# A change to a kernel

A Trainium2 kernel in raw Bass. Each change is traced through the code before it is run; then its result is given, and at the end why.

## The inputs

From the reference program:

~~~python
kernel_name = 'mk_seq_postln_d1_jaxref_r8_e8b795'
~~~

The reference program's inputs, by name, type and shape:

~~~text
L0_attn_x: float32 [4, 1024, 128]
L0_attn_Wqa: float32 [128, 64]
L0_attn_Wqb: float32 [64, 128]
L0_attn_Wkva: float32 [128, 32]
L0_attn_Wkvb: float32 [32, 64]
L0_attn_Wout: float32 [128, 128]
L0_attn_bout: float32 [128]
L0_ffn_Wqkv: float32 [6, 128, 3072]
L0_ffn_q_scale: float32 [6, 64]
L0_ffn_k_scale: float32 [6, 64]
L0_ffn_Wo: float32 [6, 1024, 128]
L0_ffn_ln_g: float32 [6, 128]
L0_ffn_ln_b: float32 [6, 128]
L0_ffn_W1: float32 [6, 128, 682]
L0_ffn_b1: float32 [6, 682]
L0_ffn_W2: float32 [6, 341, 128]
L0_ffn_b2: float32 [6, 128]
~~~

## The kernel

This version passes the check below. Parts that the changes do not touch are left out, as marked.

~~~python
import concourse.bass as bass
from concourse import mybir
from contextlib import ExitStack
fp32 = mybir.dt.float32
bf16 = mybir.dt.bfloat16
i32 = mybir.dt.int32
ALU = mybir.AluOpType
ACT = mybir.ActivationFunctionType
AX = mybir.AxisListType
P = 128
BATCH, SEQ, DIM = 4, 1024, 128
MASKED = -1e30
DEPTH, HEADS, DH, WINDOW = 6, 16, 64, 32
INNER = HEADS * DH
FF = DIM * 4 * 2 // 3
FF_BLOCKS = [(0, 128), (128, 128), (256, FF - 256)]
QK_SCALE = 8.0
PAIR = 2 * P
POS = SEQ // PAIR
ROUNDS = DEPTH * BATCH
PAIRS = ROUNDS * POS
MAX_LAG = 3
HP = HEADS // 2
RSQRT_MAGIC = 0x5F3759DF
FLT_MAX = 3.4028235e38
SMALL = dict(g=0, b=1, b1a=2, b1g=5, b2=8)
N_SMALL = 9
class Ring:
    def __init__(self, stage_names):
        self.stage_names = stage_names
        self.full = len(stage_names)
        self.slots = {name: i % 3 for i, (name, _) in enumerate(stage_names)}
    def names_of_step(self, t):
        return [n for n, _ in self.stage_names] if isinstance(t, int) and MAX_LAG <= t < PAIRS else self.names(t)
    def last_in_bank(self, step, name):
        names, slot = self.names(step.t), self.slots[name]
        start, t = 0, step.t
        found = [i for i in range(names.index(name)) if self.slots[names[i]] == slot]
        while not found:
            t = t - 1
            if isinstance(t, int) and t < -1:
                return None
            names = self.names_of_step(t)
            start -= len(names)
            found = [start + i for i in range(len(names)) if self.slots[names[i]] == slot]
        return found[-1]
    def needed(self, step, name, after=None):
        places = [self.last_in_bank(step, name)]
        if after is not None:
            places.append(self.names(step.t).index(after))
        places = [p for p in places if p is not None]
        return self.before(step.t) + max(places) + 1 if places else None
    def names(self, t):
        return [s for s, lag in self.stage_names if not isinstance(t, int) or 0 <= t - lag < PAIRS]
    def before(self, t):
        if isinstance(t, int) and t < MAX_LAG:
            return sum(len(self.names(s)) for s in range(-1, t))
        if isinstance(t, int) and t > PAIRS:
            return self.before(t - 1) + len(self.names(t - 1))
        return self.full * (t - MAX_LAG) + self.before_full()
    def before_full(self):
        return sum(len(self.names(s)) for s in range(-1, MAX_LAG))
    def at(self, step, name):
        return self.slots[name], self.before(step.t) + self.names(step.t).index(name)
class Step:
    def __init__(self, layer, b, p):
        self.layer, self.b, self.p = layer, b, p
        self.f = BATCH * layer + b
        self.t = POS * self.f + p
    def pair(self, lag):
        return Pair(self, lag)
class Pair:
    def __init__(self, step, lag):
        self.step, self.lag = step, lag
        q = step.p - lag
        self.p = q % POS
        self.f = step.f + q // POS
        self.layer = step.layer + (step.b + q // POS) // BATCH
        self.n = step.t - lag
        self.par = self.p % 2
        self.k = 2 * self.f + self.p // 2
        self.exists = not isinstance(self.n, int) or 0 <= self.n < PAIRS
def dram_rows(region, f, row, count):
    return region[bass.ds(f, 1), row:row + count, :].rearrange("one t d -> (one t) d")
def local_layers(nc, x_dram, x1_dram, w):
    with ExitStack() as ctx:
        def sb(name, shape, dt=fp32):
            return ctx.enter_context(nc.sbuf_tensor(name, shape, dt))
        def sem(name):
            return ctx.enter_context(nc.semaphore(name))
        w_qkv = sb("w_qkv", [P, 3 * INNER])
        w_o = sb("w_o", [P, HP, DIM])
        w_1 = sb("w_1", [P, 2 * FF])
        w_2 = sb("w_2", [P, 3, DIM])
        small = sb("small", [P, N_SMALL])
        qk_row = sb("qk_row", [P, 4, DH])
        rotary = sb("rotary", [P, SEQ // P, 4, DH])
        table = sb("table", [P, SEQ // P, 2, 4, DH // 2])
        ident = sb("ident", [P, P])
        ident_b = sb("ident_b", [P, P], bf16)
        mask = sb("mask", [P, 2, 4, 2, 2 * WINDOW], bf16)
        xs = [sb(f"xs{i}", [P, 2, DIM]) for i in range(2)]
# ... lines 103 to 135 left out
        xnT = sb("xnT", [P, PAIR])
        gate = sb("gate", [P, 3, PAIR])
        bank_d = [ctx.enter_context(nc.psum_tensor(f"bank_d{i}", [P, 512], fp32)) for i in range(3)]
        scores = ctx.enter_context(nc.psum_tensor("scores", [P, HP, 2, 2 * WINDOW], fp32))
        bank_a = [ctx.enter_context(nc.psum_tensor(f"bank_a{i}", [P, 512], fp32)) for i in range(3)]
        chunks = [(a, kind, c) for a in range(2) for kind in "qk" for c in range(2)]
        chunks += [(a, "v", c) for a in range(2) for c in range(2)]
        qk_chunks, v_chunks = chunks[:8], chunks[8:]
        EARLY = 4
        early, late = [(x, -1) for x in qk_chunks[:EARLY]], [(x, 0) for x in qk_chunks[EARLY:]]
        v0, v1, v2, v3 = ((x, 0) for x in v_chunks)
        ring_d = Ring(late + [("aA", 3), ("aB", 3), ("y", 2)] + early + [("y2", 3)])
        ring_a = Ring([(f"qk{i}", 1) for i in range(8)]
                      + [v0, ("xn", 3), ("yT", 2), ("gA", 3), ("PT0", 1), ("PT1", 1), v1, ("gB", 3), v2,
                         ("PT2", 1), ("PT3", 1), v3, ("xT", -1)]
                      + [("O00", 1), ("O01", 1), ("O10", 1), ("O11", 1), ("y2T", 3)])
        constants_ready = sem("constants_ready")
        rotary_in = sem("rotary_in")
        zeros_ready = sem("zeros_ready")
        xs_in = [sem(f"xs_in{i}") for i in range(2)]
        xr_in = [sem(f"xr_in{i}") for i in range(2)]
        xs1_in = [sem(f"xs1_in{i}") for i in range(2)]
        v_back_in = [sem(f"v_back_in{i}") for i in range(2)]
        x1_out, x2_out = sem("x1_out"), sem("x2_out")
        wqk_in, wv_in, wo_in, wffn_in, qkrow_in = sem("wqk_in"), sem("wv_in"), sem("wo_in"), sem("wffn_in"), sem("qkrow_in")
        d_filled, d_free = sem("d_filled"), sem("d_free")
        a_filled, a_free = sem("a_filled"), sem("a_free")
        squared = sem("squared")
        var_ready = sem("var_ready")
        qk_ready = sem("qk_ready")
        table_ready = sem("table_ready")
        scores_ready, scores_used = sem("scores_ready"), sem("scores_used")
        exp_done, inv_ready, prob_ready = sem("exp_done"), sem("inv_ready"), sem("prob_ready")
        xn_ready = sem("xn_ready")
        v_link = sem("v_link")
        p_link = sem("p_link")
        INIT = 4
        block = ctx.enter_context(nc.Block())
        def rounds(eng, step_fn, last_fn=None):
            for b in range(BATCH):
                for p in range(POS):
                    step_fn(Step(0, b, p))
            with nc.Fori(1, DEPTH, engines=[eng.engine], hint_back_edge=True) as layer:
                for b in range(BATCH):
                    for p in range(POS):
                        step_fn(Step(layer, b, p))
            for t in range(PAIRS, PAIRS + MAX_LAG):
                step_fn(Step(DEPTH, 0, t - PAIRS))
        def prev(s):
            if s.p:
                return Step(s.layer, s.b, s.p - 1)
            return Step(s.layer, s.b - 1, POS - 1) if s.b else Step(s.layer - 1, BATCH - 1, POS - 1)
        def chunk_at(pair, i):
            s = pair.step
            if i < EARLY and pair.lag == 0:
                s = prev(s)
            return ring_d.at(s, chunks[i])
        def in_rounds(s):
            return not isinstance(s.t, int) or s.t < PAIRS
        def later(n, first=1):
            return not isinstance(n, int) or n >= first
        def runs(pair):
            return pair.exists
        @block.sync
        def _(sp):
            def load_w_qkv(layer, lo, hi, done):
                sp.dma_start(w_qkv[:, lo:hi], w["Wqkv"][bass.ds(layer, 1), :, lo:hi]
                             .rearrange("one k n -> (one k) n")).then_inc(done, 16)
            def load_qk_rows(layer):
                sp.dma_start(qk_row[:, :, :], w["qk_rows"][bass.ds(layer, 1), :]
                             .rearrange("one (r d) -> one r d", d=DH).to_broadcast([P, 4, DH])).then_inc(qkrow_in, 16)
            def load_wo(layer):
                sp.dma_start(w_o[:, :, :], w["Wo"][bass.ds(layer, 1), :, :]
                             .rearrange("one (c k) n -> k (one c) n", k=P)).then_inc(wo_in, 16)
            def load_ffn(layer):
                layer = bass.ds(layer, 1)
                sp.dma_start(w_1[:, :], w["W1"][layer, :, :].rearrange("one k n -> (one k) n")).then_inc(wffn_in, 16)
                sp.dma_start(w_2[:, 0:2, :], w["W2"][layer, 0:2 * P, :]
                             .rearrange("one (c k) n -> k (one c) n", k=P)).then_inc(wffn_in, 16)
                sp.dma_start(w_2[0:FF - 2 * P, 2, :], w["W2"][layer, 2 * P:FF, :]
                             .rearrange("one k n -> (one k) n")).then_inc(wffn_in, 16)
                sp.dma_start(small[:, :], w["small"][layer, :, :].rearrange("one k n -> (one k) n")).then_inc(wffn_in, 16)
            def load_shifted(dst, region, f, p, s):
                row = 1 + PAIR * p
                lo = dram_rows(region, f, row, PAIR).rearrange("(a t) d -> t a d", a=2)
                hi = dram_rows(region, f, row - 1, PAIR).rearrange("(a t) d -> t a d", a=2)
                sp.dma_start(dst[:, :, 0:DIM // 2], lo[:, :, 0:DIM // 2]).then_inc(s, 16)
                sp.dma_start(dst[:, :, DIM // 2:DIM], hi[:, :, DIM // 2:DIM]).then_inc(s, 16)
            def load_xs(pair):
                load_shifted(xs[pair.par], x_dram, pair.f, pair.p, xs_in[pair.par])
            sp.dma_start(rotary[:, :, :, :], w["rotary"]).then_inc(rotary_in, 16)
            load_xs(Step(0, 0, 0).pair(0))
            load_w_qkv(0, 0, 2 * INNER, wqk_in)
            load_qk_rows(0)
# ... lines 230 to 232 left out
            def step(s):
                new, now, back1, back2, back3 = (s.pair(lag) for lag in (-1, 0, 1, 2, 3))
                if not isinstance(s.t, int) or s.t > MAX_LAG:
                    sp.wait_ge(x2_out, 16 * (s.t - MAX_LAG))
                if runs(now):
                    load_xs(new)
                if runs(back2):
                    sp.dma_start(xr[back2.par][:, :, :], dram_rows(x_dram, back2.f, 1 + PAIR * back2.p, PAIR)
                                 .rearrange("(a t) d -> t a d", a=2)).then_inc(xr_in[back2.par], 16)
                if runs(now) and s.b == 0 and s.p == 0:
                    sp.wait_ge(table_ready, POS * (s.layer + 1))
                    load_qk_rows((s.layer + 1) % DEPTH)
                if runs(now) and s.b == BATCH - 1 and s.p == POS - 1:
                    sp.wait_ge(d_filled, chunk_at(now, 7)[1] + 1)
                    load_w_qkv((s.layer + 1) % DEPTH, 0, 2 * INNER, wqk_in)
                if runs(back2):
                    sp.wait_ge(d_free, ring_d.at(s, "y")[1] + 1)
# ... lines 250 to 255 left out
                    for lo, hi, r in ((0, DIM // 2, row), (DIM // 2, DIM, row - 1)):
                        sp.dma_start(xs1[back2.par][:, :, lo:hi], x1_dram[r:r + PAIR, lo:hi]
                                     .rearrange("(a t) d -> t a d", a=2)).then_inc(xs1_in[back2.par], 16)
                if runs(back2) and s.b == 0 and s.p == 1 and in_rounds(s):
                    load_wo(s.layer)
                if runs(now):
# ... lines 262 to 267 left out
                    sp.dma_start(dst[0:q, 0, :], old[P - q:P, 1, :]).then_inc(done, 16)
                    if s.b == BATCH - 1 and s.p == POS - 1:
                        load_w_qkv((s.layer + 1) % DEPTH, 2 * INNER, 3 * INNER, wv_in)
                if runs(back3):
                    sp.wait_ge(d_free, ring_d.at(s, "y2")[1] + 1)
                    sp.dma_start(dram_rows(x_dram, back3.f + BATCH, 1 + PAIR * back3.p, PAIR)
                                 .rearrange("(a t) d -> t a d", a=2), x2[back3.par][:, :, :]).then_inc(x2_out, 16)
                    if s.b == 0 and s.p == 2 and in_rounds(s):
                        load_ffn(s.layer)
            rounds(sp, step)
            sp.wait_ge(x2_out, 16 * PAIRS)
        @block.tensor
        def _(pe):
            def fill_d(s, name):
                needed = ring_d.needed(s, name)
                if needed is not None:
                    pe.wait_ge(d_free, needed)
                return bank_d[ring_d.slots[name]]
            def fill_a(s, name, after=None):
                needed = ring_a.needed(s, name, after)
                if needed is not None:
                    pe.wait_ge(a_free, needed)
                return bank_a[ring_a.slots[name]]
            def transpose_x(s):
                new = s.pair(-1)
                pe.wait_ge(xs_in[new.par], 32 * (new.k + 1))
                bank = fill_a(s, "xT")
                for a in range(2):
                    last = nc.tensor.transpose(bank[:, P * a:P * (a + 1)], xs[new.par][:, a, :], ident[:, :])
                last.then_inc(a_filled, 1)
            def project(s, i):
                a, kind, c = chunks[i]
                if i == 0:
                    if s.b == BATCH - 1 and s.p == POS - 1:
                        pe.wait_ge(wqk_in, 16 * (s.layer + 2))
                    pe.wait_ge(a_free, ring_a.at(s, "xT")[1] + 1)
                if i == 8 and s.b == 0 and s.p == 0:
                    pe.wait_ge(wv_in, 16 * (s.layer + 1))
                bank = (fill_d if i < 8 else fill_a)(s, chunks[i])
                col = INNER * "qkv".index(kind) + 512 * c
                nc.tensor.matmul(bank[:, :], xT[:, P * a:P * (a + 1)], w_qkv[:, col:col + 512],
                                 start=True, stop=True).then_inc(d_filled if i < 8 else a_filled, 1)
            def transpose_probs(s, pair, ph):
                pe.wait_ge(prob_ready, 2 * pair.n + ph + 1)
                for half in range(2):
                    i = 2 * ph + half
                    bank = fill_a(s, f"PT{i}")
                    for j in range(4):
                        hp = 4 * half + j
                        last = nc.tensor.transpose(
                            bank[:, P * j:P * (j + 1)],
                            prob[ph][:, 2 * hp:2 * hp + 2, :].rearrange("p u k -> p (u k)"), ident[:, :])
                    last.then_inc(a_filled, 1)
            def times_v(s, pair, half):
                if half == 0:
                    pe.wait_ge(v_back_in[pair.par], 48 * (pair.k + 1))
                banks = [fill_a(s, f"O{half}{u}", after="PT3") for u in range(2)]
                nc.tensor.matmul(banks[1][:, 0:2], ident_b[:, :], ident_b[:, 0:2], start=True, stop=True)
                for j in range(4):
                    hp = 4 * half + j
                    for a in range(2):
                        for ph in range(2):
                            src = (v if ph else v_back)[pair.par]
                            col = P * j + 64 * a + 32 * ph
                            for u in range(2):
                                for h2 in range(2):
                                    h = 2 * hp + h2
                                    last = nc.tensor.matmul(
                                        banks[u][64 * h2:64 * h2 + 64, col:col + 32],
                                        src[64 * u:64 * u + 64, a, DH * h:DH * (h + 1)],
                                        probT[ph][64 * u:64 * u + 64, hp, 32 * (2 * h2 + a):32 * (2 * h2 + a) + 32],
                                        start=True, stop=True)
                last.then_inc(a_filled, 2)
            def transpose_qk(s, pair, i):
                a, kind, half = i // 4, (i // 2) % 2, i % 2
                if i % 4 == 0:
                    pe.wait_ge(qk_ready, 2 * pair.n + a + 1)
                bank = fill_a(s, f"qk{i}")
                for j in range(4):
                    col = INNER * kind + P * (4 * half + j)
                    last = nc.tensor.transpose(bank[:, P * j:P * (j + 1)], qk_rot[:, a, col:col + P], ident[:, :])
                last.then_inc(a_filled, 1)
            def score(s, pair, ph, half):
                if half == 0:
                    pe.wait_ge(a_free, ring_a.at(s, "qk7")[1] + 1)
                    n = 2 * pair.n + ph
                    if later(n):
                        pe.wait_ge(scores_used, n)
                first = pair.p == 0 and ph == 0
                bank = scores[:, 4 * half:4 * half + 4, :, :]
                nc.tensor.matmul(bank, ident_b[:, :], mask[:, int(first), :, :, :], start=True, stop=False,
                                 skip_group_check=True)
                for hp in range(4 * half, 4 * half + 4):
                    for u in range(2):
                        for h2 in range(2):
                            for a in range(2):
                                win = 4 * a + 2 * u + ph
                                row = 32 * (2 * h2 + a)
                                last = nc.tensor.matmul(
                                    scores[row:row + 32, hp, u, :],
                                    qT[64 * h2:64 * h2 + 64, hp, 32 * win:32 * win + 32],
                                    kT[pair.par][64 * h2:64 * h2 + 64, hp, 32 * win:32 * win + 64],
                                    start=False, stop=True, skip_group_check=True)
                if half:
                    last.then_inc(scores_ready, 1)
            def times_wo(s):
                if s.b == 0 and s.p == 2 and in_rounds(s):
                    pe.wait_ge(wo_in, 16 * (s.layer + 1))
                pe.wait_ge(a_free, ring_a.at(prev(s), "O11")[1] + 1)
                bank = fill_a(s, "yT")
                for hp in range(HP):
                    last = nc.tensor.matmul(bank[:, 0:PAIR], w_o[:, hp, :], attnT[:, hp, :],
                                            start=(hp == 0), stop=(hp == HP - 1))
                last.then_inc(a_filled, 1)
            def transpose_pair(s, name, src):
                on_a = name == "xn"
                bank = (fill_a if on_a else fill_d)(s, name)
                for a in range(2):
                    last = nc.tensor.transpose(bank[:, P * a:P * (a + 1)], src(a), ident[:, :])
                last.then_inc(a_filled if on_a else d_filled, 1)
            def ffn_up(s, name):
                group = (0, 1) if name[1] == "A" else (2,)
                on_a, lo = (True, FF) if name[0] == "g" else (False, 0)
                bank = fill_a(s, name, after="xn") if on_a else fill_d(s, name)
                for k in group:
                    first, width = FF_BLOCKS[k]
                    col = PAIR * (k - group[0])
                    last = nc.tensor.matmul(bank[0:width, col:col + PAIR], w_1[:, lo + first:lo + first + width],
                                            xnT[:, :], start=True, stop=True)
                last.then_inc(a_filled if on_a else d_filled, 1)
            def ffn_down(s):
                pe.wait_ge(d_free, ring_d.at(s, "aB")[1] + 1)
                bank = fill_a(s, "y2T")
                for k, (first, width) in enumerate(FF_BLOCKS):
                    last = nc.tensor.matmul(bank[:, 0:PAIR], w_2[0:width, k, :], gate[0:width, k, :],
                                            start=(k == 0), stop=(k == 2))
                last.then_inc(a_filled, 1)
            pe.wait_ge(constants_ready, INIT)
            transpose_x(Step(-1, BATCH - 1, POS - 1))
            for i in range(EARLY):
                project(Step(-1, BATCH - 1, POS - 1), i)
            def step(s):
                now, back1, back2, back3 = (s.pair(lag) for lag in (0, 1, 2, 3))
                def project_now(*which):
                    if runs(now):
                        for i in which:
                            project(s, i)
                def project_next(i):
                    if s.pair(-1).exists:
                        project(s, i)
# ... lines 418 to 435 left out
                if runs(back3):
                    if s.b == 0 and s.p == 3:
                        pe.wait_ge(wffn_in, 64 * (s.layer + 1))
                    ffn_up(s, "gA")
# ... lines 440 to 471 left out
        def _(act):
            def filled(s, name):
                slot, n = ring_a.at(s, name)
                act.wait_ge(a_filled, n + 1)
                return bank_a[slot]
            def square(pair, i):
                if not runs(pair):
                    return
                slot, n = chunk_at(pair, i)
                act.wait_ge(d_filled, n + 1)
                j, c = divmod(i, 2)
                if j >= 2 or later(pair.n):
                    m = chunk_at(pair, 2 * j - 3)[1] if j >= 2 else chunk_at(pair.step.pair(pair.lag + 1), 2 * j + 5)[1]
                    act.wait_ge(d_free, m + 1)
                nc.scalar.activation(sq[j % 2][:, 8 * c:8 * c + 8, :], bank_d[slot][:, :].rearrange("p (h d) -> p h d", d=DH),
                                     ACT.Square).then_inc(squared, 1)
            def copy_v(s, i):
                now = s.pair(0)
                if not runs(now):
                    return
                a, _, c = chunks[i]
                bank = filled(s, chunks[i])
                if i == 8 and later(now.n):
                    act.wait_ge(v_back_in[1 - now.par], 48 * (prev(s).pair(0).k + 1))
                nc.scalar.activation(v[now.par][:, a, 512 * c:512 * (c + 1)], bank[:, :], ACT.Copy).then_inc(a_free, 1)
            def copy_x(s):
                bank = filled(s, "xT")
                nc.scalar.activation(xT[:, :], bank[:, 0:PAIR], ACT.Copy).then_inc(a_free, 1)
            def copy_qk(s, pair, i):
# ... lines 501 to 503 left out
                if kind == 0:
                    out = qT[:, hps, P * a:P * (a + 1)]
                else:
                    out = kT[pair.par][:, hps, WINDOW + P * a:WINDOW + P * (a + 1)]
                    if a == 1:
                        nxt = kT[1 - pair.par][:, hps, 0:WINDOW]
                        nc.scalar.activation(nxt, bank[:, :, P - WINDOW:P], ACT.Copy,
                                             scale=0.0 if pair.p == POS - 1 else 1.0)
                nc.scalar.activation(out, bank, ACT.Copy).then_inc(a_free, 1)
            def exponentials(pair, ph):
                act.wait_ge(scores_used, 2 * pair.n + ph + 1)
                nc.scalar.activation(prob[ph][:, :, :], prob[ph][:, :, :], ACT.Exp).then_inc(exp_done, 1)
            def copy_probs(s, ph):
                for half in range(2):
                    bank = filled(s, f"PT{2 * ph + half}")
                    nc.scalar.activation(probT[ph][:, 4 * half:4 * half + 4, :], bank[:, :].rearrange("p (j t) -> p j t", t=P),
                                         ACT.Copy).then_inc(a_free, 1)
            def copy_attnT(s, half, u):
                bank = filled(s, f"O{half}{u}")
                tokens = attnT[:, 4 * half:4 * half + 4, :].rearrange("p j (a u q) -> p j a u q", a=2, u=2)
                nc.scalar.activation(tokens[:, :, :, u, :], bank[:, :].rearrange("p (j a q) -> p j a q", j=4, a=2),
                                     ACT.Copy).then_inc(a_free, 1)
            def gates(s, part):
                bank = filled(s, "g" + part)
                group = (0, 1) if part == "A" else (2,)
                for k in group:
                    width = FF_BLOCKS[k][1]
                    last = nc.scalar.activation(gate[0:width, k, :], bank[0:width, PAIR * (k - group[0]):PAIR * (k - group[0] + 1)],
                                                ACT.Gelu, bias=small[0:width, SMALL["b1g"] + k:SMALL["b1g"] + k + 1])
                last.then_inc(a_free, 1)
            def step(s):
# ... lines 535 to 546 left out
                if runs(back3):
                    if s.b == 0 and s.p == 3:
                        act.wait_ge(wffn_in, 64 * (s.layer + 1))
                    bank = filled(s, "xn")
# ... lines 551 to 584 left out
            act.wait_ge(constants_ready, INIT)
            copy_x(Step(-1, BATCH - 1, POS - 1))
            for i in range(EARLY):
                square(Step(-1, BATCH - 1, POS - 1).pair(-1), i)
            rounds(act, step)
        @block.vector
        def _(dve):
            links = [0]
            def link(ins):
                links[0] += 1
                ins.then_inc(v_link, 1)
                dve.wait_ge(v_link, links[0])
            def filled(s, name):
                slot, n = ring_d.at(s, name)
                dve.wait_ge(d_filled, n + 1)
                return bank_d[slot]
            def softmax_shift(s, ph):
                if not runs(s.pair(1)):
                    return
                n = 2 * s.pair(1).n + ph
                dve.wait_ge(scores_ready, n + 1)
                sc = scores[:, :, :, :].rearrange("p h u k -> p (h u) k")
                link(nc.vector.tensor_reduce(row_max[:, ph, :], sc, AX.X, ALU.max))
                if later(n, 2):
                    dve.wait_ge(a_filled, ring_a.at(prev(s), f"PT{2 * ph + 1}")[1] + 1)
                nc.vector.tensor_tensor(prob[ph][:, :, :], sc,
                                        row_max[:, ph, :].unsqueeze(2).to_broadcast([P, HEADS, 2 * WINDOW]),
                                        ALU.subtract).then_inc(scores_used, 1)
            def softmax_sum(s, ph):
                if not runs(s.pair(1)):
                    return
                n = 2 * s.pair(1).n + ph
                dve.wait_ge(exp_done, n + 1)
                link(nc.vector.tensor_reduce(row_sum[:, ph, :], prob[ph][:, :, :], AX.X, ALU.add))
                nc.vector.reciprocal(inv_sum[:, ph, :], row_sum[:, ph, :]).then_inc(inv_ready, 1)
            def rotate(pair, i):
# ... lines 621 to 623 left out
                if i == 0:
                    dve.wait_ge(table_ready, POS * pair.layer + pair.p + 1)
                slot, n = chunk_at(pair, i)
                bank = bank_d[slot]
                t4 = table[:, 2 * pair.p + a, :, :, :]
                kq = "qk".index(kind)
                if i % 4 == 0 and (later(pair.n)):
                    dve.wait_ge(qk_ready, 2 * pair.n + a - 1)
                dve.wait_ge(squared, 8 * pair.n + i + 1)
# ... lines 633 to 640 left out
            def variances(s):
                back3 = s.pair(3)
                dve.wait_ge(xs1_in[back3.par], 32 * (back3.k + 1))
                if later(back3.n):
                    dve.wait_ge(xn_ready, back3.n)
                for a in range(2):
                    last = nc.vector.bn_stats(stats[:, a, :], xs1[back3.par][:, a, :])
                link(last)
                for a in range(2):
                    last = nc.vector.bn_aggr(mean_var[:, a, :], stats[:, a, :])
                last.then_inc(var_ready, 1)
            def hidden_units(s, part):
                group = (0, 1) if part == "A" else (2,)
                bank = filled(s, "a" + part)
                dve.wait_ge(a_free, ring_a.at(s, "g" + part)[1] + 1)
                for k in group:
                    width = FF_BLOCKS[k][1]
                    last = nc.vector.scalar_tensor_tensor(
                        gate[0:width, k, :], bank[0:width, PAIR * (k - group[0]):PAIR * (k - group[0] + 1)],
                        small[0:width, SMALL["b1a"] + k:SMALL["b1a"] + k + 1], gate[0:width, k, :], ALU.add, ALU.mult)
                last.then_inc(d_free, 1)
            def step(s):
# ... lines 663 to 673 left out
                if runs(back3):
                    if s.b == 0 and s.p == 3:
                        dve.wait_ge(wffn_in, 64 * (s.layer + 1))
                    hidden_units(s, "A")
# ... lines 678 to 688 left out
                if runs(back3):
# ... lines 690 to 692 left out
                    nc.vector.tensor_tensor(x2[back3.par][:, :, :], bank[:, 0:PAIR].rearrange("p (a d) -> p a d", a=2),
                                            x1[back3.par][:, :, :], ALU.add).then_inc(d_free, 1)
                if s.p == POS - 1:
                    nc.vector.sem_clear(v_link)
                    links[0] = 0
            nc.vector.memset(v[1][:, :, :], 0.0)
            dve.wait_ge(zeros_ready, 3)
            nc.vector.tensor_copy(ident_b[:, :], ident[:, :]).then_inc(constants_ready, 1)
            nc.vector.memset(kT[0][:, :, 0:WINDOW], 0.0).then_inc(constants_ready, 1)
            for i in range(EARLY):
                rotate(Step(-1, BATCH - 1, POS - 1).pair(-1), i)
            rounds(dve, step)
        @block.gpsimd
        def _(pool):
            links = [0]
            def link(ins):
                links[0] += 1
                ins.then_inc(p_link, 1)
                pool.wait_ge(p_link, links[0])
# ... lines 712 to 727 left out
            def make_table(layer, p):
                pool.wait_ge(qkrow_in, 16 * (layer + 1))
                rows = slice(2 * p, 2 * p + 2)
                for sin, quarters in ((0, slice(0, 4, 3)), (1, slice(2, 0, -1))):
                    ins = nc.gpsimd.tensor_tensor(
                        table[:, rows, :, quarters, :],
                        rotary[:, rows, sin::2, :].rearrange("p t k (o d) -> p t k o d", o=2),
                        qk_row[:, sin::2, :].rearrange("p k (o d) -> p k o d", o=2).unsqueeze(1)
                        .to_broadcast([P, 2, 2, 2, DH // 2]), ALU.mult)
                ins.then_inc(table_ready, 1)
            pool.wait_ge(rotary_in, 16)
            for p in range(POS):
                make_table(0, p)
            def add_products(s, a):
                link(nc.gpsimd.tensor_tensor(products[:, a, :, 0, :], products[:, a, :, 0, :], products[:, a, :, 1, :], ALU.add))
# ... lines 743 to 757 left out
            def normalise_x1(pair):
                pool.wait_ge(var_ready, pair.n + 1)
                link(nc.gpsimd.tensor_tensor(var_eps[:, :], mean_var[:, :, 1], epsilon[:, :], ALU.add))
                nc.gpsimd.tensor_scalar(neg_mean[:, :], mean_var[:, :, 0], -1.0, 1.0, ALU.mult, ALU.mult)
                link(nc.gpsimd.tensor_tensor(rstd[:, :], var_eps[:, :], minus_half[:, :], ALU.pow))
                for a in range(2):
                    last = nc.gpsimd.tensor_scalar(xn[:, a, :], xs1[pair.par][:, a, :], neg_mean[:, a:a + 1],
                                                   rstd[:, a:a + 1], ALU.add, ALU.mult)
                last.then_inc(xn_ready, 1)
            def norm_qk(s, a):
                back1 = s.pair(1)
                if runs(back1):
                    pool.wait_ge(a_filled, ring_a.at(s, f"qk{4 * a + 3}")[1] + 1)
                nc.gpsimd.tensor_tensor(qk_rot[:, a, :].rearrange("p (h d) -> p h d", d=DH),
                                        products[:, a, :, 0, :],
                                        rnorm[:, a, 0:2 * HEADS].unsqueeze(2).to_broadcast([P, 2 * HEADS, DH]),
                                        ALU.mult).then_inc(qk_ready, 1)
            def normalise(pair, ph):
                pool.wait_ge(inv_ready, 2 * pair.n + ph + 1)
                nc.gpsimd.tensor_tensor(prob[ph][:, :, :], prob[ph][:, :, :],
                                        inv_sum[:, ph, :].unsqueeze(2).to_broadcast([P, HEADS, 2 * WINDOW]),
                                        ALU.mult).then_inc(prob_ready, 1)
            def step(s):
# ... lines 781 to 793 left out
                if runs(now):
# ... lines 795 to 798 left out
                    if s.b == BATCH - 1:
                        make_table(s.layer + 1, s.p)
                if s.p == POS - 1:
                    nc.gpsimd.sem_clear(p_link)
                    links[0] = 0
            rounds(pool, step)
A_HEADS, A_KV, A_DH = 16, 4, 8
Q_RANK, KV_RANK = 64, 32
TILES = SEQ // P
HALF = SEQ // 2
QB = PAIR
PARTS = 6
SPLIT = PARTS * A_DH
Q_PART, K_PART = (0, 0, 1, 0, 1, 2), (0, 1, 0, 2, 1, 0)
MAX_UNITS = [(i, half) for i in range(TILES) for half in range(1 + (i >= 4))]
MAXIMA = 4 * len(MAX_UNITS)
UNITS = [(qb, kt) for qb in range(SEQ // QB) for kt in range(2 * qb + 2)]
N_UNITS = len(UNITS)
HALF_DONE = UNITS.index((1, 3))
NEG_UNIT = N_UNITS - 3
MAX_PER_UNIT = MAXIMA // (NEG_UNIT - 1)
def rsqrt(nc, link, out, x, tmp, last):
    link(nc.vector.tensor_scalar(out.bitcast(i32), x.bitcast(i32), 1, None, ALU.logical_shift_right))
    link(nc.vector.tensor_scalar(out.bitcast(i32), out.bitcast(i32), -1.0, float(RSQRT_MAGIC), ALU.mult, ALU.add))
    for k in range(3):
        link(nc.vector.tensor_tensor(tmp, out, out, ALU.mult))
        link(nc.vector.scalar_tensor_tensor(tmp, tmp, -0.5, x, ALU.mult, ALU.mult))
        (last if k == 2 else link)(nc.vector.scalar_tensor_tensor(out, tmp, 1.5, out, ALU.add, ALU.mult))
def maxima_at(u):
    return range(MAXIMA)[MAX_PER_UNIT * u:MAX_PER_UNIT * (u + 1)]
PREPARE = ["xT0", "xT1", "pr0", "pr1", "kv0", "kv1", "kv2", "kv3"]
class MiscFills:
    def __init__(self):
        start = ["tq0", "tq1", "tk", "next tq0", "next tq1", "next tk", "nm"]
        self.names = [(-1, name) for name in start]
        for g in range(A_KV):
            for u in range(N_UNITS):
                self.names += [(g, name) for name in self.at_unit(g, u)]
            self.names.append((g, "oa1"))
        self.names += [(A_KV, name) for name in ("ao0", "ao1", "y0", "y1")]
    @staticmethod
    def at_unit(g, u):
        at = {HALF_DONE + 2: ["oa0"]}
        if g < A_KV - 1:
            at[NEG_UNIT] = ["nm"]
        if g < A_KV - 2:
            at |= {NEG_UNIT + 1: ["tq0", "tq1"], NEG_UNIT + 2: ["tk"]}
        if g == A_KV - 1:
            free = [v for v in range(N_UNITS) if v not in at]
            at |= {v: [name] for v, name in zip(free, PREPARE)}
        return at.get(u, [])
    def number(self, b, g, name):
        if isinstance(b, int) and b == -1:
            return PREPARE.index(name)
        return len(self.names) * b + (len(PREPARE) + self.names.index((g, name)))
    def prepared(self, b, name):
        if isinstance(b, int) and b == 0:
            return self.number(-1, None, name)
        return self.number(b - 1, A_KV - 1, name)
def mla_attention(nc, x_in, x_dram, neg_dram, w):
    with ExitStack() as ctx:
        def sb(name, shape, dt=fp32):
            return ctx.enter_context(nc.sbuf_tensor(name, shape, dt))
        def sem(name):
            return ctx.enter_context(nc.semaphore(name))
        def psum(name, shape):
            return ctx.enter_context(nc.psum_tensor(name, shape, fp32))
# ... lines 866 to 871 left out
        ident = sb("a_ident", [P, P])
        ident_b = sb("a_ident_b", [P, P], bf16)
        mask_q = sb("mask_q", [P, P], bf16)
        mask_k = sb("mask_k", [P, P], bf16)
# ... lines 876 to 918 left out
        NEXT_AT = {11: "tq0", 23: "tq1", 35: "tk"}
        READY = 3
        block = ctx.enter_context(nc.Block())
        def batches(eng, body):
            body(0)
            with nc.Fori(1, BATCH, engines=[eng.engine], hint_back_edge=True) as b:
                body(b)
        def later(b):
            return not isinstance(b, int) or b > 0
        @block.sync
        def _(sp):
            def load_x(b):
                sp.dma_start(x[:, :, :], x_in[bass.ds(b, 1), :, :].rearrange("one (t p) d -> p (one t) d", p=P)).then_inc(x_load, 16)
# ... lines 932 to 941 left out
            def neg_rows(g, G, number):
                sp.wait_ge(m_free, number + 1)
                sp.dma_start(neg_dram, negT[:, :]).then_inc(neg_out, 16)
                sp.wait_ge(neg_out, 16 * (G + 1))
                for h2 in range(2):
                    row = 64 * h2 + SPLIT
                    sp.dma_start(qx[g][row:row + 3, :, :].rearrange("r j q -> r (j q)"),
                                 neg_dram[48 * h2:48 * h2 + 48, :].rearrange("(r c) q -> r (c q)", r=3)).then_inc(neg_in, 16)
            def body(b):
                if later(b):
                    sp.wait_ge(y_ready, b)
                sp.dma_start(xr[:, :, :], x_in[bass.ds(b, 1), :, :].rearrange("one (t p) d -> p (one t) d", p=P)).then_inc(xr_in, 16)
                sp.wait_ge(m_free, fills.prepared(b, "xT1") + 1)
                load_x((b + 1) % BATCH)
                for g in range(A_KV):
                    neg_rows(g, A_KV * b + g, fills.number(b, g - 1, "nm"))
                sp.wait_ge(y_ready, b + 1)
                sp.dma_start(x_dram[bass.ds(b, 1), 1:1 + SEQ, :].rearrange("one (t p) d -> p (one t) d", p=P), y[:, :, :]).then_inc(y_out, 16)
            batches(sp, body)
            sp.wait_ge(y_out, 16 * BATCH)
            sp.wait_ge(x_load, 16 * (BATCH + 1))
        @block.tensor
        def _(pe):
            def fill(number):
                if not isinstance(number, int) or number >= 1:
                    pe.wait_ge(m_free, number)
            def prep(num, name):
                n = num(name)
                k = int(name[-1])
                if name[:2] == "xT":
                    fill(n)
# ... lines 973 to 984 left out
            def transpose_split(n, g, name):
                fill(n)
                for t in range(TILES):
                    if name == "tk":
                        src = k_split[:, t, g, :, :]
                    else:
                        h = 4 * g + 2 * int(name[-1])
                        src = q_split[:, t, h:h + 2, :]
                    last = nc.tensor.transpose(misc_b[:, P * t:P * (t + 1)], src.rearrange("p a c -> p (a c)"), ident_b[:, :])
                last.then_inc(m_filled, 1)
# ... lines 995 to 1042 left out
            def transpose_max(n):
                fill(n)
                nc.tensor.transpose(misc_b[0:96, 0:P], neg_split[:, :, :, :, :].rearrange("p a r j i -> p (a r j i)"),
                                    ident_b[:, :]).then_inc(m_filled, 1)
            def transpose_acc(n, qb):
                fill(n)
                for t in range(4):
                    last = nc.tensor.transpose(misc[:, P * t:P * (t + 1)], accT[qb][:, P * t:P * (t + 1)], ident[:, :])
                last.then_inc(m_filled, 1)
# ... lines 1052 to 1083 left out
            def attend(b, g):
                G = A_KV * b + g
# ... lines 1086 to 1088 left out
                if g < A_KV - 1:
                    pe.wait_ge(m_free, (fills.number(b, g - 1, "tk") if g else fills.number(b, -1, "next tk")) + 1)
                for u in range(N_UNITS):
                    maxima = maxima_at(u) if g < A_KV - 1 else []
# ... lines 1093 to 1118 left out
        def _(act):
            def filled(n):
                act.wait_ge(m_filled, n + 1)
            def prep(num, name):
                filled(num(name))
                k = int(name[-1])
                if name[:2] == "xT":
                    nc.scalar.activation(xT[:, HALF * k:HALF * (k + 1)], misc[:, :], ACT.Copy).then_inc(m_free, 1)
                elif name[:2] == "pr":
                    r = Q_RANK + KV_RANK
                    nc.scalar.activation(latent[:, HALF * k:HALF * (k + 1)], misc[0:r, :], ACT.Copy).then_inc(m_free, 1)
                else:
                    nc.scalar.activation(qkv[:, 2 * k:2 * k + 2, :], misc[:, 0:384].rearrange("p (t c) -> p t c", t=2),
                                         ACT.Copy).then_inc(m_free, 1)
            def split_out(n, g, name):
                filled(n)
                if name == "tk":
                    nc.scalar.activation(kx[g][0:64, 0, :], misc_b[0:64, :], ACT.Copy)
                    nc.scalar.activation(kx[g][64:P, 1, :], misc_b[64:P, :], ACT.Copy).then_inc(m_free, 1)
                else:
                    nc.scalar.activation(qx[g][:, int(name[-1]), :], misc_b, ACT.Copy).then_inc(m_free, 1)
            def neg_evacuate(n):
                filled(n)
                nc.scalar.activation(negT[:, :], misc_b[0:96, 0:P], ACT.Copy).then_inc(m_free, 1)
            for name in PREPARE:
                prep(lambda name: fills.prepared(0, name), name)
            def body(b):
# ... lines 1146 to 1151 left out
                for g in range(A_KV):
                    G = A_KV * b + g
# ... lines 1154 to 1174 left out
            def evacuate(G, half):
                act.wait_ge(av_done, N_UNITS * G + (N_UNITS if half else HALF_DONE + 1))
                nc.scalar.activation(accT[half][:, :], acc[:, :], ACT.Copy).then_inc(acc_free, 1)
            batches(act, body)
        @block.vector
        def _(dve):
            links = [0]
            def link(ins):
                links[0] += 1
                ins.then_inc(v_link, 1)
                dve.wait_ge(v_link, links[0])
# ... lines 1186 to 1220 left out
            def copy_v(g):
                v_in = qkv[:, :, DIM + 16 * g:DIM + 16 * (g + 1)].rearrange("p t (d v) -> p t d v", v=2)[:, :, :, 1]
                nc.vector.tensor_copy(vx[g][:, :, 0:A_DH], v_in)
            def reduce_unit(G, m):
                head, (i, half) = m // 12, MAX_UNITS[m % 12]
                n = MAXIMA * G + m
                dve.wait_ge(max_filled, n + 1)
                width = min(512, P * (i + 1) - 512 * half)
                col = i + 4 * half
                nc.vector.tensor_reduce(part_max[:, head, col:col + 1], s_max[m % 2][:, 0:width], AX.X, ALU.max).then_inc(max_free, 1)
# ... lines 1231 to 1243 left out
            def normalise(g, qb, n):
                dve.wait_ge(m_filled, n + 1)
                heads = misc[:, :].rearrange("p (t h c) -> p t h c", t=4, c=32)
                link(nc.vector.reciprocal(recip[:, :, :], heads[:, :, :, A_DH]))
                nc.vector.tensor_tensor(
                    attn[:, 4 * qb:4 * qb + 4, 32 * g:32 * (g + 1)].rearrange("p t (h d) -> p t h d", d=A_DH),
                    heads[:, :, :, 0:A_DH], recip[:, :, :].unsqueeze(3).to_broadcast([P, 4, 4, A_DH]), ALU.mult).then_inc(m_free, 1)
# ... lines 1251 to 1264 left out
            def prepare(b):
                dve.wait_ge(m_free, fills.prepared(b, "kv3") + 1)
                rope()
                split()
            prepare(0)
            def body(b):
# ... lines 1271 to 1275 left out
                for g in range(A_KV):
                    G = A_KV * b + g
# ... lines 1278 to 1304 left out
        def _(pool):
            nc.gpsimd.memset(ident[:, :], 0.0).then_inc(masked, 1)
            nc.gpsimd.memset(mask_q[:, :], 0.0).then_inc(masked, 1)
            pool.wait_ge(masked, 2)
            nc.gpsimd.affine_select(out=ident[:, :], in_=ident[:, :], compare_op=ALU.not_equal, fill=1.0, base=0,
                                    pattern=[[-1, P]], channel_multiplier=1).then_inc(masked, 1)
            nc.gpsimd.affine_select(out=mask_k[:, :], in_=mask_q[:, :], compare_op=ALU.is_ge, fill=MASKED, base=0,
                                    pattern=[[1, P]], channel_multiplier=-1).then_inc(masked, 1)
            pool.wait_ge(masked, 4)
            nc.gpsimd.affine_select(out=mask_q[:, :], in_=mask_q[:, :], compare_op=ALU.is_ge, fill=MASKED, base=0,
                                    pattern=[[-1, P]], channel_multiplier=1).then_inc(ready, 1)
def layer_norm(nc, link, src, out, tiles, stats, mean_var, var_eps, rstd, tmp, last):
    for t in range(tiles):
        ins = nc.vector.bn_stats(stats[:, t, :], src[:, t, :])
    link(ins)
    for t in range(tiles):
        ins = nc.vector.bn_aggr(mean_var[:, t, :], stats[:, t, :])
    link(ins)
    link(nc.vector.tensor_scalar(var_eps[:, 0:tiles], mean_var[:, 0:tiles, 1], 1e-5, None, ALU.add))
    rsqrt(nc, link, rstd[:, 0:tiles], var_eps[:, 0:tiles], tmp[:, 0:tiles], link)
    for t in range(tiles):
        ins = nc.vector.tensor_scalar(out[:, t, :], src[:, t, :], mean_var[:, t, 0:1], rstd[:, t:t + 1], ALU.subtract, ALU.mult)
    last(ins)
def closing_norm(nc, x_dram, out):
    with ExitStack() as ctx:
        def sb(name, shape, dt=fp32):
            return ctx.enter_context(nc.sbuf_tensor(name, shape, dt))
        def sem(name):
            return ctx.enter_context(nc.semaphore(name))
# ... lines 1334 to 1342 left out
        def tiled(rows):
            return rows.rearrange("(t p) d -> p t d", p=P)
        @block.sync
        def _(sp):
            for b in range(BATCH):
                sp.dma_start(x_first[b][:, :, :], tiled(x_dram[b, 1:1 + SEQ, :])).then_inc(loaded[b], 16)
                sp.dma_start(x_last[b][:, :, :], tiled(x_dram[ROUNDS + b, 1:1 + SEQ, :])).then_inc(loaded[b], 16)
            for b in range(BATCH):
                sp.wait_ge(norm_done, b + 1)
                sp.dma_start(tiled(out[b, :, :]), normed[b][:, :, :]).then_inc(stored, 16)
            sp.wait_ge(stored, 16 * BATCH)
        @block.vector
        def _(dve):
            links = [0]
            def link(ins):
                links[0] += 1
                ins.then_inc(v_link, 1)
                dve.wait_ge(v_link, links[0])
            for b in range(BATCH):
                dve.wait_ge(loaded[b], 32)
                link(nc.vector.tensor_tensor(x_first[b][:, :, :], x_first[b][:, :, :], x_last[b][:, :, :], ALU.add))
                layer_norm(nc, link, x_first[b], normed[b], TILES, stats, mean_var, var_eps, rstd, nwt,
                           lambda ins: ins.then_inc(norm_done, 1))
def clear_first_rows(nc, x_dram, x1_dram):
    with ExitStack() as ctx:
        zeros = ctx.enter_context(nc.sbuf_tensor("zeros", [P, DIM], fp32))
        zeroed, rows_out = ctx.enter_context(nc.semaphore("zeroed")), ctx.enter_context(nc.semaphore("rows_out"))
        block = ctx.enter_context(nc.Block())
        @block.vector
        def _(dve):
            nc.vector.memset(zeros[:, :], 0.0).then_inc(zeroed, 1)
        @block.sync
        def _(sp):
            sp.wait_ge(zeroed, 1)
            sp.dma_start(x_dram[:, 0, :], zeros[0:ROUNDS + BATCH, :]).then_inc(rows_out, 16)
            sp.dma_start(x1_dram[0:1, :], zeros[0:1, :]).then_inc(rows_out, 16)
            sp.wait_ge(rows_out, 32)
def build(nc, w, out):
    x_dram = nc.dram_tensor("x_layers", [ROUNDS + BATCH, 1 + SEQ, DIM], fp32, kind="Internal").ap()
    x1_dram = nc.dram_tensor("x1", [1 + SEQ, DIM], fp32, kind="Internal").ap()
    neg_dram = nc.dram_tensor("neg_max", [96, P], bf16, kind="Internal").ap()
    clear_first_rows(nc, x_dram, x1_dram)
    mla_attention(nc, w["x"], x_dram, neg_dram, w)
    local_layers(nc, x_dram, x1_dram, w)
    closing_norm(nc, x_dram, out)
def rope_tables(np):
    D = A_DH
    inv_freq = 1.0 / 10000.0 ** (np.arange(0, D, 2, dtype=np.float32) / np.float32(D))
    freqs = (np.arange(SEQ, dtype=np.float32)[:, None] * inv_freq.astype(np.float32)[None, :]).astype(np.float64)
    cos = np.repeat(np.cos(freqs), 2, axis=1)
    sin = np.repeat(np.sin(freqs), 2, axis=1) * np.where(np.arange(D) % 2, 1.0, -1.0)
    tables = []
    for heads, scale in ((A_HEADS, D ** -0.5), (A_KV, 1.0)):
        both = np.stack([np.tile(cos, (1, heads)), np.tile(sin, (1, heads))], 1) * scale
        both = both.reshape(TILES, P, 2, heads * D).transpose(1, 0, 2, 3)
        tables.append(np.ascontiguousarray(both.astype(np.float32)))
    return tables
# ... lines 1400 to 1412 left out
def pack_vectors(np, a):
    def swap(v):
        return np.concatenate([v[:, DH // 2:], v[:, :DH // 2]], 1)
    qs, ks = a["L0_ffn_q_scale"], a["L0_ffn_k_scale"]
    qk_rows = np.concatenate([qs, swap(qs), ks, swap(ks)], 1)
    small = np.zeros((DEPTH, P, N_SMALL), np.float32)
    small[:, :, SMALL["g"]], small[:, :, SMALL["b"]] = a["L0_ffn_ln_g"], a["L0_ffn_ln_b"]
    for k, (first, width) in enumerate(FF_BLOCKS):
        small[:, :width, SMALL["b1a"] + k] = a["L0_ffn_b1"][:, first:first + width]
        small[:, :width, SMALL["b1g"] + k] = a["L0_ffn_b1"][:, FF + first:FF + first + width]
    small[:, :, SMALL["b2"]] = a["L0_ffn_b2"]
    return np.ascontiguousarray(qk_rows), small
def kernel(**inputs):
# ... lines 1426 to 1437 left out
    w = {name: nc.dram_tensor(f"in_{name}_dram", value.shape, fp32, kind="ExternalInput").ap()
         for name, value in tensors.items()}
    out = nc.dram_tensor("out_dram", (BATCH, SEQ, DIM), fp32, kind="ExternalOutput").ap()
# ... lines 1441 to 1443 left out
~~~

## The check

Each version is built for the chip and then run in the instruction-level simulator with its race detector on. The run must end, and the outputs must be finite and agree with the reference within bounds. A version can fail by a data race, a semaphore race, a deadlock, NaN or inf, wrong values, a read of memory that it has not written, or a refusal by the build. The simulator fills memory that was never written with NaN and refuses most reads of bytes that still belong to an earlier tile.

## Change 1, to the kernel above

~~~diff
--- before.py
+++ after.py
@@ -31,7 +31,7 @@
         self.full = len(stage_names)
         self.slots = {name: i % 3 for i, (name, _) in enumerate(stage_names)}
     def names_of_step(self, t):
-        return [n for n, _ in self.stage_names] if isinstance(t, int) and MAX_LAG <= t < PAIRS else self.names(t)
+        return self.names(t)
     def last_in_bank(self, step, name):
         names, slot = self.names(step.t), self.slots[name]
         start, t = 0, step.t
@@ -55,7 +55,7 @@
     def before(self, t):
         if isinstance(t, int) and t < MAX_LAG:
             return sum(len(self.names(s)) for s in range(-1, t))
-        if isinstance(t, int) and t > PAIRS:
+        if isinstance(t, int) and t >= PAIRS:
             return self.before(t - 1) + len(self.names(t - 1))
         return self.full * (t - MAX_LAG) + self.before_full()
     def before_full(self):
@@ -172,10 +172,7 @@
         INIT = 4
         block = ctx.enter_context(nc.Block())
         def rounds(eng, step_fn, last_fn=None):
-            for b in range(BATCH):
-                for p in range(POS):
-                    step_fn(Step(0, b, p))
-            with nc.Fori(1, DEPTH, engines=[eng.engine], hint_back_edge=True) as layer:
+            for layer in range(DEPTH):
                 for b in range(BATCH):
                     for p in range(POS):
                         step_fn(Step(layer, b, p))
@@ -322,7 +319,6 @@
                 if half == 0:
                     pe.wait_ge(v_back_in[pair.par], 48 * (pair.k + 1))
                 banks = [fill_a(s, f"O{half}{u}", after="PT3") for u in range(2)]
-                nc.tensor.matmul(banks[1][:, 0:2], ident_b[:, :], ident_b[:, 0:2], start=True, stop=True)
                 for j in range(4):
                     hp = 4 * half + j
                     for a in range(2):
~~~

### Trace

1. The hunks, in order.
   - `names_of_step` now returns the filtered `names(t)`. It feeds `last_in_bank`, hence the PE waits on `a_free` and `d_free`.
   - `before` takes the recursive form at t = PAIRS = 96 as well.
   - `rounds` becomes a Python loop over layers 0..5 on all five engines, so every `s.t` is an int.
   - `times_v` loses the two-column bf16 matmul into `banks[1]`, which carried no wait or increment.

2. Counting, first trips. `before(t)` for t < 3 sums `names(-1)` up to `names(t-1)`. `names(-1)` holds only lag -1 stages: `xT` on ring_a and four early chunks on ring_d. At t=3, `before` gives `before_full()`, the same sum. These steps were already ints, so nothing shifts.

3. Middle trip, t=50. Every lag from -1 to 3 satisfies `0 <= t - lag < PAIRS`, so ring_a holds 26 names, and `before(50)` = 26*47 + before_full. The symbolic form gave the same number. `names_of_step(49)` is also full.

4. Last trips. At t=95, lag -1 gives 96, which does not exist, so ring_a has 25 names (no `xT`) and ring_d lacks the four early chunks. Does t=96 count that? `before(96)` = `before(95) + len(names(95))`, the reduced count. `before(95)` uses 26*92, correct because steps 3..94 are full. Counts then match if the engines skip those stages: `project_next` tests `s.pair(-1).exists` and `square` tests `runs(pair)`. The callers of `transpose_x`, `copy_x` and `rotate` are left out, and no guess is made about them.

5. Does the backward search still find the right bank user at t=96? Slots come from the full list: O11 is index 24, slot 0; `y2T` is 25, slot 1. `at(prev(s), "O11")` is now before(95)+23 after the absent `xT`, which is the number actually filled. The reduced list and reduced execution agree.

6. Integers in address expressions: `bass.ds(layer, 1)` already took 0. At t=95, `load_xs(new)` uses f=24, and `x_layers` has 28 regions. `(s.layer + 1) % DEPTH` gives 0. `make_table(6, p)` waits `qkrow_in` at 112: seven row loads of 16, one initial and six in the layers. It is met.

7. Which waits vanish with the skipped work? At t=95 `load_xs(new)` and the `wqk_in` load are still issued, while PE's wait `16 * (s.layer + 2)` sits in `project(s, 0)`, now skipped. Can these writes outlive the block and hit `closing_norm`'s buffers? The Trainium skill's page "DMA: Bandwidth & Descriptors" says one queue does not order completions. Printed waits leave the final `wv_in` load in the same position in the base: its printed consumer is at i == 8 of a step with b=0, p=0, and the tail projects nothing. Block-exit handling and the allocation in `closing_norm` are unseen. This stays an open risk, without an established overlap.

8. Link semaphores: `sem_clear(v_link)` and `links[0] = 0` still occur at each p=3, and the next round counts from 1. Same per-round sequence on one engine.

9. Removed matmul, values. Are columns 0:2 of `banks[1]` needed? For j=0..3, a=0..1, ph=0..1, col = 128j+64a+32ph runs over 0,32,...,480; with width 32 this covers 512 columns, and h2 covers both partition halves. Each matmul has `start=True`, so old bits add nothing. Bank contents before the copy are complete without it.

10. Removed matmul, row tiles. u=0 reads partitions 0..63, u=1 reads 64..127. In half 0 they write slots 0 and 1; in half 1, slots 2 and 0. Bank 0 thus goes from row tile 0 (O00) to row tile 1 (O11). "PSUM — Partial Sum Buffer" warns that different row tiles must not write one bank together. Does anything else separate them? `fill_a` for O11 finds O00 as last in its bank and waits `a_free` past it; `copy_attnT` increments that only after `a_filled`, raised by half 0's last matmul. "TensorE: Matmul & The Clock Gate" states matmuls complete in program order, so O00's writes are over. O01 in slot 1 follows v3, likewise waited through `a_free`. Within a half, the two row tiles use different banks.

11. The weighing: the counts agree, the bank change is closed by the `a_free` wait, and coverage is complete. Riskiest access is row tile 64..127 writing bank 0 for O11, closed by `fill_a(s, f"O{half}{u}", after="PT3")`. The remaining doubts are the unawaited last loads and unseen guards at t=95. The forecast is a pass, held with moderate confidence.

Verdict before the run: it passes the check (chance of passing: 66 in 100).

### Result

The version passed the check. It also gave the right result on a Trainium2 chip.

## Why change 1 passed

A near version deadlocked:

~~~text
DeadlockException: Deadlock detected!
simulate(): machine quiescent with 54 timeline(s) still parked — deadlock:
  core 0 I-46332: parked on SemWait { wait: SyncWait { sync_type: semaphore, id: 144, ant_name: Some("a_free"), wait_mode: sem_ge_imm, wait_value: Some(2467), wait_reg: None }, receive_overhead_ns: 29 }
  core 0 I-54755: parked on SemWait { wait: SyncWait { sync_type: semaphore, id: 143, ant_name: Some("a_filled"), wait_mode: sem_ge_imm, wait_value: Some(2468), wait_reg: None }, receive_overhead_ns: 8 }
~~~

From that version to this one:

~~~diff
--- before.py
+++ after.py
@@ -32,5 +32,5 @@
         self.slots = {name: i % 3 for i, (name, _) in enumerate(stage_names)}
     def names_of_step(self, t):
-        return [n for n, _ in self.stage_names] if isinstance(t, int) and MAX_LAG <= t < PAIRS else self.names(t)
+        return self.names(t)
     def last_in_bank(self, step, name):
         names, slot = self.names(step.t), self.slots[name]
@@ -56,5 +56,5 @@
         if isinstance(t, int) and t < MAX_LAG:
             return sum(len(self.names(s)) for s in range(-1, t))
-        if isinstance(t, int) and t > PAIRS:
+        if isinstance(t, int) and t >= PAIRS:
             return self.before(t - 1) + len(self.names(t - 1))
         return self.full * (t - MAX_LAG) + self.before_full()
~~~

The tightest place is the first drain step, t = 96. With a Python loop, `s.t` is 95 as an int, so `names(95)` drops `xT` (lag -1 would be pair 96): 25 ring_a fills, not 26. `before_full()` is 1 + 5 + 21 + 22 = 49, so `before(95)` = 26*92 + 49 = 2441 and 2466 fills precede t = 96. `if isinstance(t, int) and t >= PAIRS:` gives 2466.

With `t > PAIRS` the near version took 26*93 + 49 = 2467, one too many. `qk0` is the first fill of t = 96. It brings `a_filled` to 2467, but `filled` asks for n + 1 = 2468. `qk1` reuses the slot of `y2T`, the last fill of step 95, so PE asks for `a_free` 2467 while only 2466 can have been freed. These are the two values in the message. It does not name the instructions, so assigning them to `qk1` and `qk0` is inferred from the counts, but is very likely.

In the passing kernel the same `t > PAIRS` was right. The last `Fori` trip has a symbolic `t`, `exists` is true, and `xT` is filled there too, making 26. The rule comes from the code: `before` must equal the fills really issued.

The trace in hindsight. The forecast was right. Step 4 decided it: it takes `before(96)` from the 25 names of step 95, though it never forms the totals 2441 and 2466. Step 10's bank argument also recounts correctly: O00 and O11 in slot 0, O01 in slot 1, O10 in slot 2. Steps 4 and 7 rested partly on left-out lines, the callers at t = 95 and the block exit. The pass settles that fills and counts agree at the drain, and that the removed matmul was not needed for this check. The late loads of step 7 did no visible harm in the simulator run or the chip run; that their order is guaranteed is not shown.

To carry over. When a runtime loop is unrolled into Python ints, recompute the cumulative semaphore counts at the first drain step, because stages that a symbolic index always issued may now be filtered out of the last trip.
